# A change to a kernel

A Trainium2 kernel in raw Bass. Each change is traced through the code before it is run; then its result is given, and at the end why.

## The inputs

From the reference program:

~~~python
kernel_name = 'mk_xattn_ffn_d1_seqx_r8_34cb50'
~~~

The reference program's inputs, by name, type and shape:

~~~text
x: float32 [4, 256, 256]
ctx_1024: float32 [4, 256, 128]
L0_xattn_in_proj_w: float32 [256, 128]
L0_xattn_conv_w: float32 [256, 4]
L0_xattn_conv_b: float32 [256]
L0_xattn_x_proj_w: float32 [40, 256]
L0_xattn_dt_proj_w: float32 [256, 8]
L0_xattn_dt_proj_b: float32 [256]
L0_xattn_A_log: float32 [256, 16]
L0_xattn_D: float32 [256]
L0_ffn_gate_w: float32 [1024, 256]
L0_ffn_gate_b: float32 [1024]
L0_ffn_val_w: float32 [1024, 256]
L0_ffn_val_b: float32 [1024]
L0_ffn_out_w: float32 [256, 1024]
L0_ffn_out_b: float32 [256]
~~~

## The kernel

This version passes the check below. Parts that the changes do not touch are left out, as marked.

~~~python
from contextlib import ExitStack
import concourse.bass as bass
from concourse import mybir
F32 = mybir.dt.float32
BF16 = mybir.dt.bfloat16
I32 = mybir.dt.int32
ALU = mybir.AluOpType
ACT = mybir.ActivationFunctionType
AX = mybir.AxisListType
P = 128
B, L, DM, DI = 4, 256, 128, 256
G, BG = 2, 2
EH, LB = DI // P, L // P
NS, DR, TAPS = 16, 8, 4
GT = BG * LB
W = BG * L
HID = 4 * DI
HT = HID // P
BANK = 512
CH = HID // BANK
MAGIC = 12582912.0
RSQRT_SEED = float(0x5F3759DF)
EPS = 1e-5
FLOOR = 1e-5
QMAX = 127.0
NDR = 3
NST = 3
NWS = 4
UNITS = NS * EH
CROW = P
BIAS_AT = (20, 21, 25, 26, 30, 31)
SPLIT = 96
def work_tiles():
    order = ["ctx0", "conv0", "conv1", "xproj", "dtw", "xc00", "xc01", "proj0", "pre00", "pre01",
             "ctx1", "xc10", "xc11", "z0", "z1", "z2", "z3", "proj1", "pre10", "pre11", "wsum"]
    order += [f"w{m}{k}" for m in "gvo" for k in range(4)]
    for g in range(G):
        order += [f"acol{g}", f"q{g}0", f"q{g}1"]
        order += [f"gate{g}{t}{c}" for t in range(GT) for c in range(CH)]
        order += [f"val{g}{t}{c}" for t in range(GT) for c in range(CH)]
        for t in range(GT):
            order += [f"gt{g}{t}{k}" for k in range(CH)] + [f"out{g}{t}"]
    return {name: (i % 2, i // 2) for i, name in enumerate(order)}
def block_program(nc, x, ctx, in_proj_w, conv_w, conv_b, x_proj_w, dt_proj_w, dt_proj_b, A_log, D,
                  gate_w, gate_b, val_w, val_b, out_w, out_b, out):
    TILE = work_tiles()
    stack = ExitStack()
    with stack:
        def sb(name, shape, dt=F32):
            return stack.enter_context(nc.sbuf_tensor(name, shape, dt))
        def pb(name, shape, dt=F32):
            return stack.enter_context(nc.psum_tensor(name, shape, dt))
        def sem(name):
            return stack.enter_context(nc.semaphore(name))
        ident = sb("ident", [P, P])
        ones = sb("ones", [P, P])
        pick = sb("pick", [CROW, 2 * NS], BF16)
        sel = sb("sel", [CROW, 2 * NS, P], BF16)
        ctx_in = sb("ctx_in", [P, B * LB, DM])
        x_in = sb("x_in", [P, B * LB, DI])
        inproj = sb("inproj", [P, EH, DM])
        convw = sb("convw", [P, EH, TAPS])
        convb = sb("convb", [P, EH])
        xproj = sb("xproj", [DR + 2 * NS, DI])
        dtw = sb("dtw", [P, EH, DR])
# ... lines 66 to 76 left out
        wtapT = sb("wtapT", [P, TAPS, EH, P])
        ctxT = sb("ctxT", [P, G, BG, L + TAPS - 1])
# ... lines 79 to 81 left out
        proj = sb("proj", [CROW, W])
        split_hi = sb("split_hi", [CROW, W], BF16)
        split_mid = sb("split_mid", [CROW, W], BF16)
        cparts = sb("cparts", [CROW, G, W], BF16)
        bsb = sb("bsb", [P, 2, W])
        pre = sb("pre", [P, 2, W])
        mag = sb("mag", [P, 2, W])
        lnw = sb("lnw", [P, 2, W])
# ... lines 90 to 93 left out
        drive = sb("drive", [P, NDR, EH, W])
        state = sb("state", [P, NST, W])
# ... lines 96 to 99 left out
        xhat = sb("xhat", [P, B * LB, DI])
        szT = sb("szT", [P, G, GT, DI])
        wabs = sb("wabs", [P, 4])
        wgam = sb("wgam", [P, 4])
        wrec = sb("wrec", [P, 4])
        junk = xhat[:].rearrange("p t d -> p (t d)")
        gwT = sb("gwT", [P, 2, HID], BF16)
        vwT = sb("vwT", [P, 2, HID], BF16)
        owT = sb("owT", [P, HT, DI], BF16)
        grow = sb("grow", [SPLIT, HID], BF16)
        vrow = sb("vrow", [SPLIT, HID], BF16)
        bpart = wtapT[:].rearrange("p k h e -> p (k h e)").bitcast(BF16)[0:SPLIT].rearrange("p (m n) -> p m n", m=2)
# ... lines 112 to 117 left out
        acol = sb("acol", [SPLIT, W], BF16)
        qT = sb("qT", [P, 2, W], BF16)
        gv = wstage[:, 0:2].rearrange("p a b -> p (a b)").rearrange("p (t h) -> p t h", t=GT)
        gT = sb("gT", [P, 2, HT, P], BF16)
        fin = wtap[:].rearrange("p k h e -> p (k h e)").rearrange("p (t d) -> p t d", t=GT)
        work = [pb(f"work{i}", [P, BANK]) for i in range(2)]
        decay = [pb(f"decay{i}", [P, BANK]) for i in range(2)]
        bwide = pb("bwide", [P, BANK])
        cwide = pb("cwide", [P, BANK])
        ysum = pb("ysum", [P, GT, DI])
        s_first, s_small = sem("in_proj_and_taps_loaded"), sem("small_inputs_loaded")
        s_ctx = [sem(f"ctx_loaded{g}") for g in range(G)]
        s_x = [sem(f"x_loaded{g}") for g in range(G)]
        s_w, s_bias = sem("weights_loaded"), sem("biases_loaded")
        s_out = sem("out_stored")
        s_pool, s_dve, s_act = sem("pool_chain"), sem("dve_chain"), sem("act_chain")
        s_ident, s_const = sem("ident_ready"), sem("constants_ready")
        full = [sem(f"work_full{i}") for i in range(2)]
        read = [sem(f"work_read{i}") for i in range(2)]
        s_wtap = sem("wtap_ready")
        s_xhat = sem("xhat_ready")
        s_cparts = sem("cparts_ready")
# ... lines 140 to 142 left out
        s_decay = sem("decay_ready")
        s_forget = sem("first_decays_zero")
        s_sel = sem("selector_ready")
        s_bwide, s_bsb = sem("bwide_ready"), sem("bsb_ready")
        s_drive = sem("drive_ready")
        s_scan = sem("scan_done")
        s_cwide = sem("cwide_ready")
        s_wst = sem("wstate_ready")
# ... lines 151 to 159 left out
        def wait_full(eng, name):
            bank, k = TILE[name]
            eng.wait_ge(full[bank], k + 1)
            return work[bank]
        def release(ins, name):
            ins.then_inc(read[TILE[name][0]], 1)
        def wait_read(eng, name):
            bank, k = TILE[name]
            eng.wait_ge(read[bank], k + 1)
        @block.sync
        def _(sp):
# ... lines 171 to 180 left out
            row = lambda v, n: v.rearrange("(a n) -> a n", a=1).to_broadcast([n, v.shape[0]])
            sp.dma_start(gbias[:], row(gate_b, SPLIT)).then_inc(s_bias, 16)
            sp.dma_start(vbias[:], row(val_b, SPLIT)).then_inc(s_bias, 16)
            sp.dma_start(obias[:], row(out_b, P)).then_inc(s_bias, 16)
            out_v = out.rearrange("b (c p) d -> p (b c) d", p=P)
            for k in range(G * GT):
                sp.wait_ge(s_fin, k + 1)
                sp.dma_start(out_v[:, k], fin[:, k % GT]).then_inc(s_out, 16)
            sp.wait_ge(s_out, 16 * G * GT)
        @block.gpsimd
        def _(pool):
            done = [0]
            def link(ins):
                done[0] += 1
                ins.then_inc(s_pool, 1)
                pool.wait_ge(s_pool, done[0])
# ... lines 197 to 201 left out
            link(nc.gpsimd.memset(pick[:], 0.0))
            for j in range(1, 4):
                link(nc.gpsimd.affine_select(out=pick[:], in_=pick[:], compare_op=ALU.not_equal, fill=1.0,
                                             base=-32 * j, pattern=[[-1, 2 * NS]], channel_multiplier=1))
            nc.gpsimd.memset(ones[:], 1.0)
            nc.gpsimd.memset(apart[:], 0.0)
            nc.gpsimd.memset(cparts[:], 0.0).then_inc(s_const, 1)
            def skip_terms(g):
                for eh in range(EH):
# ... lines 211 to 215 left out
            def scan_drive(m):
                if m % NS == 0:
                    pool.wait_ge(s_du, EH * (m // NS + 1))
                pool.wait_ge(s_bsb, m + 1)
                if m >= NDR:
                    pool.wait_ge(s_scan, EH * (m - NDR + 1))
                nc.gpsimd.tensor_tensor(drive[:, m % NDR], du[:, m // NS],
                                        bsb[:, m % 2].unsqueeze(1).to_broadcast([P, EH, W]),
                                        ALU.mult).then_inc(s_drive, 1)
            def scale_biases():
                pool.wait_ge(s_bias, 48)
                pool.wait_ge(s_wrec, 1)
                for m, v in enumerate((gbias, vbias)):
                    nc.gpsimd.tensor_scalar(v[:], v[:], wrec[0:SPLIT, m:m + 1], 1.0,
                                            ALU.mult, ALU.mult).then_inc(s_bpool, 1)
            def bias_rest(k):
                for m, v in enumerate((gbias, vbias)):
                    pool.wait_ge(s_bact, 2 * k + m + 1)
                    nc.gpsimd.tensor_tensor(v[:], v[:], bpart[:, m], ALU.subtract).then_inc(s_bpool, 1)
            def residual(g):
                pool.wait_ge(s_x1, g + 1)
                if g:
                    pool.wait_ge(s_fin, GT * g)
                for t in range(GT):
                    last = nc.gpsimd.tensor_tensor(x1b[:, t], x1[:, t], obias[:], ALU.add)
                last.then_inc(s_x1b, 1)
            for g in range(G):
                for n in range(NS):
                    scan_drive(g * NS + n)
                    if g == 0 and n == 4:
                        skip_terms(1)
                    if g == 0 and n == 8:
                        scale_biases()
                    if g == 0 and n == 12:
                        bias_rest(0)
                    if g == 0 and n == 14:
                        bias_rest(1)
                    if g == 1 and n == 2:
                        residual(0)
            residual(1)
        @block.scalar
        def _(act):
            done = [0]
            def link(ins):
                done[0] += 1
                ins.then_inc(s_act, 1)
                act.wait_ge(s_act, done[0])
# ... lines 263 to 274 left out
                release(nc.scalar.activation(wtapT[:, 2 * k:2 * k + 2].rearrange("p k h e -> p (k h e)"), t[:],
                                             ACT.Copy), f"conv{k}")
            act.wait_ge(s_const, 1)
            nc.scalar.activation(sel[:], pick[:].unsqueeze(2).to_broadcast([CROW, 2 * NS, P]),
                                 ACT.Copy).then_inc(s_sel, 1)
            t = wait_full(act, "xproj")
            v = t[:, 0:EH * 64].rearrange("p (h k) -> p h k", h=EH)
            for j in range(1, 4):
# ... lines 283 to 286 left out
            def channels(g):
                for eh in range(EH):
                    t = wait_full(act, f"xc{g}{eh}")
                    release(nc.scalar.activation(u[:, g, eh], t[:], ACT.Silu, bias=convb[:, eh:eh + 1]), f"xc{g}{eh}")
            def projections(g):
                t = wait_full(act, f"proj{g}")
                if g:
                    act.wait_ge(s_cparts, g)
                release(nc.scalar.activation(proj[:], t[0:CROW, :], ACT.Copy), f"proj{g}")
            def pre_delta(g, eh):
                t = wait_full(act, f"pre{g}{eh}")
                if g:
                    act.wait_ge(s_du, EH * (g - 1) + eh + 1)
                nc.scalar.activation(mag[:, eh], t[:], ACT.Abs, bias=dtb[:, eh:eh + 1])
                release(nc.scalar.activation(pre[:, eh], t[:], ACT.Identity, bias=dtb[:, eh:eh + 1]), f"pre{g}{eh}")
            def exp_ln(g, eh):
                wait_read(act, f"pre{g}{eh}")
                link(nc.scalar.activation(mag[:, eh], mag[:, eh], ACT.Exp, scale=-1.0))
                nc.scalar.activation(lnw[:, eh], mag[:, eh], ACT.Ln, bias=1.0).then_inc(s_expln, 1)
            def spread_b(m):
                act.wait_ge(s_bwide, m + 1)
                if m >= 2:
                    act.wait_ge(s_drive, m - 1)
                nc.scalar.activation(bsb[:, m % 2], bwide[:], ACT.Copy).then_inc(s_bsb, 1)
            def gates(k):
                t = wait_full(act, f"z{k}")
                g, b = divmod(k, BG)
                release(nc.scalar.activation(szT[:, g, b * LB:(b + 1) * LB].rearrange("p c e -> p (c e)"), t[:],
                                             ACT.Silu), f"z{k}")
            def decays(i):
# ... lines 317 to 319 left out
                    act.wait_ge(s_du, EH * g + eh + 1)
                if i == 0:
                    act.wait_ge(s_forget, 1)
                if i >= 2:
                    act.wait_ge(s_scan, i - 1)
                v = decay[i % 2][:].rearrange("p (b l) -> p b l", b=BG)
                d = delta[:, g, eh].rearrange("p (b l) -> p b l", b=BG)
                nc.scalar.activation(v[:, :, 1:L], d[:, :, 1:L], ACT.Exp,
                                     scale=aneg[:, eh, n:n + 1]).then_inc(s_decay, 1)
            def weight_sum(m):
                if m == 0:
                    act.wait_ge(s_w, 48)
                else:
                    act.wait_ge(s_wabs, m)
                nc.scalar.activation(junk, (gw, vw, ow)[m].rearrange("p a b -> p (a b)"), ACT.Abs,
                                     accum_out=wabs[:, m:m + 1]).then_inc(s_wabs, 1)
            def weight_round(m):
                act.wait_ge(s_wrec, 1)
                v = (gw, vw, ow)[m].rearrange("p a b -> p (a b)")
                nc.scalar.activation(v, v, ACT.Copy, bias=MAGIC, scale=wrec[:, m:m + 1]).then_inc(s_wmag, 1)
# ... lines 340 to 364 left out
            def ffn_silu(g, t, c):
                name = f"gate{g}{t}{c}"
                bank = wait_full(act, name)
                if t == 0 and c == 0:
                    act.wait_ge(s_deq, g + 1)
                release(nc.scalar.activation(gv[:, t, c * BANK:(c + 1) * BANK], bank[:], ACT.Silu,
                                             scale=gam[:, 2, t:t + 1]), name)
            def ffn_hidden(g, step):
                t, k = divmod(step, 3)
                if k == CH:
                    return
                name = f"gt{g}{t}{k}"
                bank = wait_full(act, name)
                release(nc.scalar.activation(gT[:, t % 2, 4 * k:4 * k + 4].rearrange("p h t -> p (h t)"), bank[:],
                                             ACT.Copy, bias=-MAGIC), name)
            act.wait_ge(s_small, 16 * 6)
            channels(0)
            projections(0)
# ... lines 383 to 386 left out
            link(nc.scalar.activation(aneg[:], aneg[:], ACT.Copy, scale=-1.0))
            exp_ln(0, 0)
            exp_ln(0, 1)
            spread_b(0)
            spread_b(1)
            for j in range(UNITS):
                decays(j)
                if j == 1:
                    channels(1)
                    for k in range(B):
                        gates(k)
                    spread_b(2)
                if j % EH == 0 and j:
                    spread_b(j // EH + 2)
                if j == 6:
                    projections(1)
                if j == 8:
                    pre_delta(1, 0)
                if j == 9:
                    exp_ln(1, 0)
                if j == 10:
                    pre_delta(1, 1)
                if j == 11:
                    exp_ln(1, 1)
                if j in (4, 5, 7):
                    weight_sum(min(j - 4, 2))
                if j in (15, 16, 17):
                    weight_round(j - 15)
                if 20 <= j < 32:
                    weight_rows((j - 20) // 4, (j - 20) % 4)
                if j in BIAS_AT:
                    bias_part(*divmod(BIAS_AT.index(j), 2))
            for j in range(UNITS):
                decays(UNITS + j)
                if j % EH == 0 and UNITS + j < 2 * UNITS - 2 * EH:
                    spread_b((UNITS + j) // EH + 2)
                if j == 2:
                    ffn_columns(0)
                if j == 6:
                    for k in range(GT * CH):
                        ffn_silu(0, k // CH, k % CH)
                if 17 <= j < 29:
                    ffn_hidden(0, j - 17)
            ffn_columns(1)
            for k in range(GT * CH):
                ffn_silu(1, k // CH, k % CH)
            for k in range(12):
                ffn_hidden(1, k)
        @block.vector
        def _(dve):
            done = [0]
            def link(ins):
                done[0] += 1
                ins.then_inc(s_dve, 1)
                dve.wait_ge(s_dve, done[0])
# ... lines 442 to 473 left out
            def context(g):
                t = wait_full(dve, f"ctx{g}")
                release(nc.vector.tensor_copy(ctxT[:, g, :, TAPS - 1:],
                                              t[:].rearrange("p (b l) -> p b l", b=BG)), f"ctx{g}")
# ... lines 478 to 499 left out
            def scan(i):
                dve.wait_ge(s_decay, i + 1)
                dve.wait_ge(s_drive, i // EH + 1)
                if i >= NST:
                    dve.wait_ge(s_wst, i - NST + 1)
                nc.vector.tensor_tensor_scan(state[:, i % NST], decay[i % 2][:], drive[:, i // EH % NDR, i % EH], 0.0,
                                             ALU.mult, ALU.add).then_inc(s_scan, 1)
            def weigh(i):
                dve.wait_ge(s_scan, i + 1)
                dve.wait_ge(s_cwide, i // EH + 1)
                if i >= NWS:
                    dve.wait_ge(s_ysum, i - NWS + 1)
                nc.vector.tensor_tensor(wstate[:, i % NWS], state[:, i % NST], cwide[:],
                                        ALU.mult).then_inc(s_wst, 1)
# ... lines 514 to 527 left out
            def weight_scales():
                t = wait_full(dve, "wsum")
                release(nc.vector.tensor_scalar(wgam[:, 0:3], t[:, 0:3], 1.0 / (DI * HID), FLOOR, ALU.mult, ALU.max),
                        "wsum")
                wait_read(dve, "wsum")
                nc.vector.reciprocal(wrec[:, 0:3], wgam[:, 0:3]).then_inc(s_wrec, 1)
            def clip_weights(m):
                dve.wait_ge(s_wmag, m + 1)
                v = wstage[:, m]
                nc.vector.tensor_scalar(v, v, MAGIC + 1.0, MAGIC - 1.0, ALU.min, ALU.max).then_inc(s_wclip, 1)
# ... lines 538 to 563 left out
            def ffn_value(g, t, c):
                name = f"val{g}{t}{c}"
                bank = wait_full(dve, name)
                wait_read(dve, f"gate{g}{t}{c}")
                v = gv[:, t, c * BANK:(c + 1) * BANK]
                release(nc.vector.scalar_tensor_tensor(v, bank[:], gam[:, 3, t:t + 1], v, ALU.mult, ALU.mult), name)
# ... lines 570 to 590 left out
            deltas(0, 0)
            deltas(0, 1)
            context(1)
            for j in range(UNITS):
                scan(j)
                if j:
                    weigh(j - 1)
                if j == 8:
                    split_c(1)
                if j in (11, 13):
                    deltas(1, (j - 11) // 2)
                if j == 12:
                    weight_scales()
                if j in (17, 19, 21):
                    clip_weights((j - 17) // 2)
            weigh(UNITS - 1)
            for j in range(UNITS):
                scan(UNITS + j)
                if j:
                    weigh(UNITS + j - 1)
                if j == 0:
                    gate_and_add(0)
                    ffn_input(0)
                if 9 <= j < 17:
                    t, c = divmod(j - 9, CH)
                    ffn_value(0, t, c)
                    if c == CH - 1:
                        ffn_quantise(0, t)
                if j >= 20 and j % 3 == 2:
                    ffn_output(0, (j - 20) // 3)
            weigh(2 * UNITS - 1)
            gate_and_add(1)
            ffn_input(1)
            for t in range(GT):
                for c in range(CH):
                    ffn_value(1, t, c)
                ffn_quantise(1, t)
            for t in range(GT):
                ffn_output(1, t)
        @block.tensor
        def _(pe):
            def work_tile(name):
                bank, k = TILE[name]
                if k:
                    pe.wait_ge(read[bank], k)
                return work[bank]
            def fill(ins, name):
                ins.then_inc(full[TILE[name][0]], 1)
            def turn(dst, src, **flags):
                return nc.tensor.matmul(dst, lhsT=src, rhs=ident[0:src.shape[0], 0:src.shape[0]], start=True,
                                        stop=True, is_transpose=True, **flags)
            def context(g):
                name = f"ctx{g}"
                t = work_tile(name)
                pe.wait_ge(s_ctx[g], 16)
                for k in range(GT):
                    last = turn(t[:, k * P:(k + 1) * P], ctx_in[:, g * GT + k])
                fill(last, name)
# ... lines 649 to 661 left out
            t = work_tile("xproj")
# ... lines 663 to 665 left out
            t = work_tile("dtw")
# ... lines 667 to 669 left out
            def convolve(g):
                if g == 0:
                    pe.wait_ge(s_const, 1)
                    wait_read(pe, "conv1")
                wait_read(pe, f"ctx{g}")
                for eh in range(EH):
                    name = f"xc{g}{eh}"
                    t = work_tile(name)
                    for k in range(TAPS):
                        last = nc.tensor.matmul(t[:], lhsT=wtapT[:, k, eh], rhs=ctxT[:, g, :, k:k + L],
                                                start=k == 0, stop=k == TAPS - 1)
                    fill(last, name)
            def project(g):
                name = f"proj{g}"
# ... lines 684 to 707 left out
            def add_to_y(src, g, eh, start):
                for k in range(GT):
                    last = nc.tensor.matmul(ysum[:, k, eh * P:(eh + 1) * P], lhsT=src[:, k * P:(k + 1) * P],
                                            rhs=ident[:], start=start and k % LB == 0, stop=True,
                                            is_transpose=True, skip_group_check=True)
                return last
            def skips(g):
                if g:
                    pe.wait_ge(s_gated, g)
                for eh in range(EH):
                    pe.wait_ge(s_skip, EH * g + eh + 1)
                    add_to_y(skip[:, g, eh], g, eh, eh == 0)
            def spread_b(m):
                if m % NS == 0:
                    pe.wait_ge(s_cparts, m // NS + 1)
                if m == 0:
                    pe.wait_ge(s_sel, 1)
                if m:
                    pe.wait_ge(s_bsb, m)
                nc.tensor.matmul(bwide[:], lhsT=sel[:, m % NS], rhs=cparts[:, m // NS], start=True,
                                 stop=True).then_inc(s_bwide, 1)
            def spread_c(m):
                if m:
                    pe.wait_ge(s_wst, EH * m)
                nc.tensor.matmul(cwide[:], lhsT=sel[:, NS + m % NS], rhs=cparts[:, m // NS], start=True,
                                 stop=True).then_inc(s_cwide, 1)
            def sum_step(i):
                g, j = divmod(i, UNITS)
                pe.wait_ge(s_wst, i + 1)
                add_to_y(wstate[:, i % NWS], g, j % EH, False).then_inc(s_ysum, 1)
            def scan_step(i):
                m = i // EH
                if i % EH == 0 and m + 2 < G * NS:
                    spread_b(m + 2)
                if i % EH == 0 and m:
                    spread_c(m)
                if i == UNITS + 1:
                    skips(1)
                if i:
                    sum_step(i - 1)
            def weight_sum():
                t = work_tile("wsum")
                pe.wait_ge(s_wabs, 3)
                fill(nc.tensor.matmul(t[:, 0:3], lhsT=ones[:], rhs=wabs[:, 0:3], start=True, stop=True), "wsum")
            def weight_rows(m, k):
# ... lines 753 to 799 left out
            def ffn_output(g, t):
                name = f"out{g}{t}"
                bank = work_tile(name)
                wait_read(pe, f"gt{g}{t}{CH - 1}")
                for h in range(HT):
                    last = nc.tensor.matmul(bank[:, 0:DI], lhsT=gT[:, t % 2, h], rhs=owT[:, h], start=h == 0,
                                            stop=h == HT - 1)
                fill(last, name)
            def ffn_step(g, j):
                if j == 2:
                    ffn_columns(g)
                if j == 5:
                    ffn_product(g, 0, 0, "gate")
                    ffn_product(g, 0, 1, "gate")
                if j == 6:
                    for k in range(2, GT * CH):
                        ffn_product(g, k // CH, k % CH, "gate")
                if 8 <= j < 16:
                    ffn_product(g, (j - 8) // CH, j % CH, "val")
                if 16 <= j < 28:
                    t, k = divmod(j - 16, 3)
                    if k < 2:
                        ffn_hidden(g, t, k)
                    else:
                        ffn_output(g, t)
            convolve(0)
            project(0)
            pre_delta(0, 0)
            pre_delta(0, 1)
            context(1)
            spread_b(0)
            spread_c(0)
            spread_b(1)
            convolve(1)
            for k in range(B):
                gates(k)
            skips(0)
            for j in range(UNITS):
                scan_step(j)
                if j == 4:
                    project(1)
                if j in (6, 7):
                    pre_delta(1, j - 6)
                if j == 9:
                    weight_sum()
                if 19 <= j < 31:
                    weight_rows((j - 19) // 4, (j - 19) % 4)
            for j in range(UNITS):
                scan_step(UNITS + j)
                ffn_step(0, j)
            sum_step(2 * UNITS - 1)
            for j in range(2, UNITS):
                ffn_step(1, j)
_INS = ["x", "ctx_1024", "L0_xattn_in_proj_w", "L0_xattn_conv_w", "L0_xattn_conv_b", "L0_xattn_x_proj_w",
        "L0_xattn_dt_proj_w", "L0_xattn_dt_proj_b", "L0_xattn_A_log", "L0_xattn_D", "L0_ffn_gate_w",
        "L0_ffn_gate_b", "L0_ffn_val_w", "L0_ffn_val_b", "L0_ffn_out_w", "L0_ffn_out_b"]
def kernel(**inputs):
# ... lines 857 to 861 left out
    for name in _INS:
        a = np.ascontiguousarray(inputs[name])
        arrays[f"in_{name}"] = a
        args.append(nc.dram_tensor(f"in_{name}", a.shape, mybir.dt.from_np(a.dtype), kind="ExternalInput").ap())
    args.append(nc.dram_tensor("out_0", (B, L, DI), F32, kind="ExternalOutput").ap())
# ... lines 867 to 870 left out
~~~

## The check

Each version is built for the chip and then run in the instruction-level simulator with its race detector on. The run must end, and the outputs must be finite and agree with the reference within bounds. A version can fail by a data race, a semaphore race, a deadlock, NaN or inf, wrong values, a read of memory that it has not written, or a refusal by the build. The simulator fills memory that was never written with NaN and refuses most reads of bytes that still belong to an earlier tile. The race detector takes semaphore waits and drains, with what follows from them, as order. Queue order serves between TensorE's matmuls and transposes, except in the row-tile case below; on another engine it does not order a compute instruction's write after an earlier compute instruction's read, whatever the distance. It also counts as data races, when nothing orders them, two engines on one PSUM bank and 32-partition quadrant, reads included; two matmuls from different row tiles of one tiling mode into one bank and quadrant; and two Pool instructions in which different Q7 cores both read or both write the same 16 partitions, the cores being counted from each operand's start partition. A wait on an engine's compute instruction covers its earlier compute instructions. Most reads of SBUF or PSUM bytes last written under another tensor's name are refused, padding included.

## Change 1, to the kernel above

~~~diff
--- before.py
+++ after.py
@@ -24,23 +24,44 @@
 FLOOR = 1e-5
 QMAX = 127.0
 NDR = 3
+ND = 3
+NB = 2
+NBB = 3
+PERIOD = 7
 NST = 3
 NWS = 4
 UNITS = NS * EH
 CROW = P
-BIAS_AT = (20, 21, 25, 26, 30, 31)
+ACT_WSUM = (3, 5, 7)
+ACT_ROUND = (18, 22, 24)
+ACT_BIAS = (21, 23, 29, 31, 33, 35)
+POOL_BIAS = (13, 17)
+DVE_CLIP = (20, 24, 27)
+PE_ROWS = (26, 27, 28, 29, 31, 33)
+ACT_ROWS = (28, 29, 30, 31, 34, 36)
+PE_GATES, ACT_GATES = (17, 23), (20, 26)
+FFN0 = 38
 SPLIT = 96
 def work_tiles():
-    order = ["ctx0", "conv0", "conv1", "xproj", "dtw", "xc00", "xc01", "proj0", "pre00", "pre01",
-             "ctx1", "xc10", "xc11", "z0", "z1", "z2", "z3", "proj1", "pre10", "pre11", "wsum"]
-    order += [f"w{m}{k}" for m in "gvo" for k in range(4)]
+    first = ["ctx0", "conv0", "conv1", "xproj", "dtw", "xc00", "xc01", "proj0", "pre00", "pre01", "ctx1"]
+    scans = [f"xc1{eh}" for eh in range(EH)] + ["proj1", "wsum", "pre10", "pre11", "z0", "z1", "z2", "z3"]
+    scans += [f"w{m}{k}" for m in "gvo" for k in range(4)]
+    last = []
     for g in range(G):
-        order += [f"acol{g}", f"q{g}0", f"q{g}1"]
-        order += [f"gate{g}{t}{c}" for t in range(GT) for c in range(CH)]
-        order += [f"val{g}{t}{c}" for t in range(GT) for c in range(CH)]
-        for t in range(GT):
-            order += [f"gt{g}{t}{k}" for k in range(CH)] + [f"out{g}{t}"]
-    return {name: (i % 2, i // 2) for i, name in enumerate(order)}
+        part = [f"acol{g}", f"q{g}0", f"q{g}1"]
+        for t in range(GT + g):
+            if t < GT:
+                part += [f"gate{g}{t}{c}" for c in range(CH)] + [f"val{g}{t}{c}" for c in range(CH)]
+            if t >= g:
+                part += [f"gt{g}{t - g}{k}" for k in range(CH)] + [f"out{g}{t - g}"]
+        scans, last = (scans + part, last) if g == 0 else (scans, part)
+    tiles, used = {}, [0] * 8
+    for names, banks in ((first, (0, 1, 2, 3)), (scans, (0, 1)), (last, (0, 1, 4, 5, 6, 7))):
+        for i, name in enumerate(names):
+            bank = banks[i % len(banks)]
+            tiles[name] = (bank, used[bank])
+            used[bank] += 1
+    return tiles
 def block_program(nc, x, ctx, in_proj_w, conv_w, conv_b, x_proj_w, dt_proj_w, dt_proj_b, A_log, D,
                   gate_w, gate_b, val_w, val_b, out_w, out_b, out):
     TILE = work_tiles()
@@ -54,8 +75,8 @@
             return stack.enter_context(nc.semaphore(name))
         ident = sb("ident", [P, P])
         ones = sb("ones", [P, P])
-        pick = sb("pick", [CROW, 2 * NS], BF16)
-        sel = sb("sel", [CROW, 2 * NS, P], BF16)
+        pick = sb("pick", [CROW, NS], BF16)
+        sel = sb("sel", [CROW, NS, P], BF16)
         ctx_in = sb("ctx_in", [P, B * LB, DM])
         x_in = sb("x_in", [P, B * LB, DI])
         inproj = sb("inproj", [P, EH, DM])
@@ -83,7 +104,7 @@
         split_hi = sb("split_hi", [CROW, W], BF16)
         split_mid = sb("split_mid", [CROW, W], BF16)
         cparts = sb("cparts", [CROW, G, W], BF16)
-        bsb = sb("bsb", [P, 2, W])
+        ball = sb("ball", [P, NBB, NB, W])
         pre = sb("pre", [P, 2, W])
         mag = sb("mag", [P, 2, W])
         lnw = sb("lnw", [P, 2, W])
@@ -102,10 +123,11 @@
         wabs = sb("wabs", [P, 4])
         wgam = sb("wgam", [P, 4])
         wrec = sb("wrec", [P, 4])
-        junk = xhat[:].rearrange("p t d -> p (t d)")
-        gwT = sb("gwT", [P, 2, HID], BF16)
-        vwT = sb("vwT", [P, 2, HID], BF16)
-        owT = sb("owT", [P, HT, DI], BF16)
+        ternary = sb("ternary", [P, 3, HT * DI], BF16)
+        gwT = ternary[:, 0].rearrange("p (d n) -> p d n", d=2)
+        vwT = ternary[:, 1].rearrange("p (d n) -> p d n", d=2)
+        owT = ternary[:, 2].rearrange("p (h d) -> p h d", h=HT)
+        junk = ternary[:].rearrange("p m n -> p (m n)").bitcast(F32)[:, 0:HT * DI]
         grow = sb("grow", [SPLIT, HID], BF16)
         vrow = sb("vrow", [SPLIT, HID], BF16)
         bpart = wtapT[:].rearrange("p k h e -> p (k h e)").bitcast(BF16)[0:SPLIT].rearrange("p (m n) -> p m n", m=2)
@@ -121,10 +143,13 @@
         gT = sb("gT", [P, 2, HT, P], BF16)
         fin = wtap[:].rearrange("p k h e -> p (k h e)").rearrange("p (t d) -> p t d", t=GT)
         work = [pb(f"work{i}", [P, BANK]) for i in range(2)]
-        decay = [pb(f"decay{i}", [P, BANK]) for i in range(2)]
-        bwide = pb("bwide", [P, BANK])
+        decay = [pb(f"decay{i}", [P, BANK]) for i in range(ND)]
         cwide = pb("cwide", [P, BANK])
         ysum = pb("ysum", [P, GT, DI])
+        yflat = ysum[:].rearrange("p t e -> p (t e)")
+        banks = [work[0][:], work[1][:], yflat[:, 0:BANK], yflat[:, BANK:2 * BANK],
+                 decay[0][:], decay[1][:], decay[2][:], cwide[:]]
+        b_rows = nc.dram_tensor("b_rows", (G * NS, W), F32, kind="Internal").ap()
         s_first, s_small = sem("in_proj_and_taps_loaded"), sem("small_inputs_loaded")
         s_ctx = [sem(f"ctx_loaded{g}") for g in range(G)]
         s_x = [sem(f"x_loaded{g}") for g in range(G)]
@@ -132,8 +157,8 @@
         s_out = sem("out_stored")
         s_pool, s_dve, s_act = sem("pool_chain"), sem("dve_chain"), sem("act_chain")
         s_ident, s_const = sem("ident_ready"), sem("constants_ready")
-        full = [sem(f"work_full{i}") for i in range(2)]
-        read = [sem(f"work_read{i}") for i in range(2)]
+        full = [sem(f"bank_full{i}") for i in range(8)]
+        read = [sem(f"bank_read{i}") for i in range(8)]
         s_wtap = sem("wtap_ready")
         s_xhat = sem("xhat_ready")
         s_cparts = sem("cparts_ready")
@@ -143,7 +168,8 @@
         s_decay = sem("decay_ready")
         s_forget = sem("first_decays_zero")
         s_sel = sem("selector_ready")
-        s_bwide, s_bsb = sem("bwide_ready"), sem("bsb_ready")
+        s_bstored = sem("b_rows_stored")
+        s_ball = [sem(f"b_loaded{i}") for i in range(NBB)]
         s_drive = sem("drive_ready")
         s_scan = sem("scan_done")
         s_cwide = sem("cwide_ready")
@@ -160,7 +186,7 @@
         def wait_full(eng, name):
             bank, k = TILE[name]
             eng.wait_ge(full[bank], k + 1)
-            return work[bank]
+            return banks[bank]
         def release(ins, name):
             ins.then_inc(read[TILE[name][0]], 1)
         def wait_read(eng, name):
@@ -182,6 +208,15 @@
             sp.dma_start(gbias[:], row(gate_b, SPLIT)).then_inc(s_bias, 16)
             sp.dma_start(vbias[:], row(val_b, SPLIT)).then_inc(s_bias, 16)
             sp.dma_start(obias[:], row(out_b, P)).then_inc(s_bias, 16)
+            for g in range(G):
+                wait_read(sp, f"proj{g}")
+                sp.dma_start(b_rows[g * NS:(g + 1) * NS], proj[32:32 + NS]).then_inc(s_bstored, 16)
+                sp.wait_ge(s_bstored, 16 * (g + 1))
+                for c in range(g * NS // NB, (g + 1) * NS // NB):
+                    if c >= NBB:
+                        sp.wait_ge(s_drive, NB * (c - NBB + 1))
+                    rows = b_rows[c * NB:(c + 1) * NB].rearrange("(a n) w -> a n w", a=1).to_broadcast([P, NB, W])
+                    sp.dma_start(ball[:, c % NBB], rows).then_inc(s_ball[c % NBB], 16)
             out_v = out.rearrange("b (c p) d -> p (b c) d", p=P)
             for k in range(G * GT):
                 sp.wait_ge(s_fin, k + 1)
@@ -202,7 +237,7 @@
             link(nc.gpsimd.memset(pick[:], 0.0))
             for j in range(1, 4):
                 link(nc.gpsimd.affine_select(out=pick[:], in_=pick[:], compare_op=ALU.not_equal, fill=1.0,
-                                             base=-32 * j, pattern=[[-1, 2 * NS]], channel_multiplier=1))
+                                             base=-32 * j - NS, pattern=[[-1, NS]], channel_multiplier=1))
             nc.gpsimd.memset(ones[:], 1.0)
             nc.gpsimd.memset(apart[:], 0.0)
             nc.gpsimd.memset(cparts[:], 0.0).then_inc(s_const, 1)
@@ -216,11 +251,12 @@
             def scan_drive(m):
                 if m % NS == 0:
                     pool.wait_ge(s_du, EH * (m // NS + 1))
-                pool.wait_ge(s_bsb, m + 1)
+                c = m // NB
+                pool.wait_ge(s_ball[c % NBB], 16 * (c // NBB + 1))
                 if m >= NDR:
                     pool.wait_ge(s_scan, EH * (m - NDR + 1))
                 nc.gpsimd.tensor_tensor(drive[:, m % NDR], du[:, m // NS],
-                                        bsb[:, m % 2].unsqueeze(1).to_broadcast([P, EH, W]),
+                                        ball[:, c % NBB, m % NB].unsqueeze(1).to_broadcast([P, EH, W]),
                                         ALU.mult).then_inc(s_drive, 1)
             def scale_biases():
                 pool.wait_ge(s_bias, 48)
@@ -242,14 +278,12 @@
             for g in range(G):
                 for n in range(NS):
                     scan_drive(g * NS + n)
-                    if g == 0 and n == 4:
+                    if g == 0 and n == 9:
                         skip_terms(1)
                     if g == 0 and n == 8:
                         scale_biases()
-                    if g == 0 and n == 12:
-                        bias_rest(0)
-                    if g == 0 and n == 14:
-                        bias_rest(1)
+                    if g * NS + n in POOL_BIAS:
+                        bias_rest(POOL_BIAS.index(g * NS + n))
                     if g == 1 and n == 2:
                         residual(0)
             residual(1)
@@ -275,7 +309,7 @@
                 release(nc.scalar.activation(wtapT[:, 2 * k:2 * k + 2].rearrange("p k h e -> p (k h e)"), t[:],
                                              ACT.Copy), f"conv{k}")
             act.wait_ge(s_const, 1)
-            nc.scalar.activation(sel[:], pick[:].unsqueeze(2).to_broadcast([CROW, 2 * NS, P]),
+            nc.scalar.activation(sel[:], pick[:].unsqueeze(2).to_broadcast([CROW, NS, P]),
                                  ACT.Copy).then_inc(s_sel, 1)
             t = wait_full(act, "xproj")
             v = t[:, 0:EH * 64].rearrange("p (h k) -> p h k", h=EH)
@@ -292,6 +326,7 @@
                 t = wait_full(act, f"proj{g}")
                 if g:
                     act.wait_ge(s_cparts, g)
+                    act.wait_ge(s_bstored, 16 * g)
                 release(nc.scalar.activation(proj[:], t[0:CROW, :], ACT.Copy), f"proj{g}")
             def pre_delta(g, eh):
                 t = wait_full(act, f"pre{g}{eh}")
@@ -303,11 +338,6 @@
                 wait_read(act, f"pre{g}{eh}")
                 link(nc.scalar.activation(mag[:, eh], mag[:, eh], ACT.Exp, scale=-1.0))
                 nc.scalar.activation(lnw[:, eh], mag[:, eh], ACT.Ln, bias=1.0).then_inc(s_expln, 1)
-            def spread_b(m):
-                act.wait_ge(s_bwide, m + 1)
-                if m >= 2:
-                    act.wait_ge(s_drive, m - 1)
-                nc.scalar.activation(bsb[:, m % 2], bwide[:], ACT.Copy).then_inc(s_bsb, 1)
             def gates(k):
                 t = wait_full(act, f"z{k}")
                 g, b = divmod(k, BG)
@@ -320,9 +350,9 @@
                     act.wait_ge(s_du, EH * g + eh + 1)
                 if i == 0:
                     act.wait_ge(s_forget, 1)
-                if i >= 2:
-                    act.wait_ge(s_scan, i - 1)
-                v = decay[i % 2][:].rearrange("p (b l) -> p b l", b=BG)
+                if i >= ND:
+                    act.wait_ge(s_scan, i - ND + 1)
+                v = decay[i % ND][:].rearrange("p (b l) -> p b l", b=BG)
                 d = delta[:, g, eh].rearrange("p (b l) -> p b l", b=BG)
                 nc.scalar.activation(v[:, :, 1:L], d[:, :, 1:L], ACT.Exp,
                                      scale=aneg[:, eh, n:n + 1]).then_inc(s_decay, 1)
@@ -369,14 +399,12 @@
                     act.wait_ge(s_deq, g + 1)
                 release(nc.scalar.activation(gv[:, t, c * BANK:(c + 1) * BANK], bank[:], ACT.Silu,
                                              scale=gam[:, 2, t:t + 1]), name)
-            def ffn_hidden(g, step):
-                t, k = divmod(step, 3)
-                if k == CH:
-                    return
-                name = f"gt{g}{t}{k}"
-                bank = wait_full(act, name)
-                release(nc.scalar.activation(gT[:, t % 2, 4 * k:4 * k + 4].rearrange("p h t -> p (h t)"), bank[:],
-                                             ACT.Copy, bias=-MAGIC), name)
+            def ffn_hidden(g, t):
+                for k in range(CH):
+                    name = f"gt{g}{t}{k}"
+                    bank = wait_full(act, name)
+                    release(nc.scalar.activation(gT[:, t % 2, 4 * k:4 * k + 4].rearrange("p h t -> p (h t)"), bank[:],
+                                                 ACT.Copy, bias=-MAGIC), name)
             act.wait_ge(s_small, 16 * 6)
             channels(0)
             projections(0)
@@ -387,51 +415,45 @@
             link(nc.scalar.activation(aneg[:], aneg[:], ACT.Copy, scale=-1.0))
             exp_ln(0, 0)
             exp_ln(0, 1)
-            spread_b(0)
-            spread_b(1)
-            for j in range(UNITS):
-                decays(j)
-                if j == 1:
+            for i in range(G * UNITS):
+                decays(i)
+                if i in ACT_WSUM:
+                    weight_sum(ACT_WSUM.index(i))
+                if i == 10:
                     channels(1)
-                    for k in range(B):
-                        gates(k)
-                    spread_b(2)
-                if j % EH == 0 and j:
-                    spread_b(j // EH + 2)
-                if j == 6:
+                if i == 13:
                     projections(1)
-                if j == 8:
-                    pre_delta(1, 0)
-                if j == 9:
-                    exp_ln(1, 0)
-                if j == 10:
-                    pre_delta(1, 1)
-                if j == 11:
-                    exp_ln(1, 1)
-                if j in (4, 5, 7):
-                    weight_sum(min(j - 4, 2))
-                if j in (15, 16, 17):
-                    weight_round(j - 15)
-                if 20 <= j < 32:
-                    weight_rows((j - 20) // 4, (j - 20) % 4)
-                if j in BIAS_AT:
-                    bias_part(*divmod(BIAS_AT.index(j), 2))
-            for j in range(UNITS):
-                decays(UNITS + j)
-                if j % EH == 0 and UNITS + j < 2 * UNITS - 2 * EH:
-                    spread_b((UNITS + j) // EH + 2)
-                if j == 2:
+                if i in (15, 16):
+                    pre_delta(1, i - 15)
+                if i in (16, 17):
+                    exp_ln(1, i - 16)
+                if i in ACT_ROUND:
+                    weight_round(ACT_ROUND.index(i))
+                if i in ACT_GATES:
+                    for k in range(2):
+                        gates(2 * ACT_GATES.index(i) + k)
+                if i in ACT_ROWS:
+                    for k in range(2):
+                        weight_rows(*divmod(2 * ACT_ROWS.index(i) + k, 4))
+                if i in ACT_BIAS:
+                    bias_part(*divmod(ACT_BIAS.index(i), 2))
+                if i == FFN0 + 2:
                     ffn_columns(0)
-                if j == 6:
-                    for k in range(GT * CH):
-                        ffn_silu(0, k // CH, k % CH)
-                if 17 <= j < 29:
-                    ffn_hidden(0, j - 17)
+                t, k = divmod(i - FFN0 - 3, PERIOD)
+                if t >= 0 and k == 0:
+                    for c in range(CH):
+                        ffn_silu(0, t, c)
+                t, k = divmod(i - FFN0 - 9, PERIOD)
+                if t >= 0 and k == 0:
+                    ffn_hidden(0, t)
+            ffn_hidden(0, GT - 1)
             ffn_columns(1)
-            for k in range(GT * CH):
-                ffn_silu(1, k // CH, k % CH)
-            for k in range(12):
-                ffn_hidden(1, k)
+            for t in range(GT + 1):
+                if t < GT:
+                    for c in range(CH):
+                        ffn_silu(1, t, c)
+                if t:
+                    ffn_hidden(1, t - 1)
         @block.vector
         def _(dve):
             done = [0]
@@ -502,7 +524,7 @@
                 dve.wait_ge(s_drive, i // EH + 1)
                 if i >= NST:
                     dve.wait_ge(s_wst, i - NST + 1)
-                nc.vector.tensor_tensor_scan(state[:, i % NST], decay[i % 2][:], drive[:, i // EH % NDR, i % EH], 0.0,
+                nc.vector.tensor_tensor_scan(state[:, i % NST], decay[i % ND][:], drive[:, i // EH % NDR, i % EH], 0.0,
                                              ALU.mult, ALU.add).then_inc(s_scan, 1)
             def weigh(i):
                 dve.wait_ge(s_scan, i + 1)
@@ -591,49 +613,50 @@
             deltas(0, 0)
             deltas(0, 1)
             context(1)
-            for j in range(UNITS):
-                scan(j)
-                if j:
-                    weigh(j - 1)
-                if j == 8:
+            for i in range(G * UNITS):
+                scan(i)
+                if i:
+                    weigh(i - 1)
+                if i == 13:
+                    weight_scales()
+                if i == 16:
                     split_c(1)
-                if j in (11, 13):
-                    deltas(1, (j - 11) // 2)
-                if j == 12:
-                    weight_scales()
-                if j in (17, 19, 21):
-                    clip_weights((j - 17) // 2)
-            weigh(UNITS - 1)
-            for j in range(UNITS):
-                scan(UNITS + j)
-                if j:
-                    weigh(UNITS + j - 1)
-                if j == 0:
+                if i in (18, 20):
+                    deltas(1, (i - 18) // 2)
+                if i in DVE_CLIP:
+                    clip_weights(DVE_CLIP.index(i))
+                if i == UNITS + 1:
                     gate_and_add(0)
+                if i == UNITS + 3:
                     ffn_input(0)
-                if 9 <= j < 17:
-                    t, c = divmod(j - 9, CH)
-                    ffn_value(0, t, c)
-                    if c == CH - 1:
-                        ffn_quantise(0, t)
-                if j >= 20 and j % 3 == 2:
-                    ffn_output(0, (j - 20) // 3)
+                t, k = divmod(i - FFN0 - 1, PERIOD)
+                if 0 <= t < GT - 1 and k in (4, 5):
+                    ffn_value(0, t, k - 4)
+                if 0 <= t < GT - 1 and k == 5:
+                    ffn_quantise(0, t)
+                if t > 0 and k == 1:
+                    ffn_output(0, t - 1)
             weigh(2 * UNITS - 1)
+            for c in range(CH):
+                ffn_value(0, GT - 1, c)
+            ffn_quantise(0, GT - 1)
             gate_and_add(1)
+            ffn_output(0, GT - 1)
             ffn_input(1)
-            for t in range(GT):
-                for c in range(CH):
-                    ffn_value(1, t, c)
-                ffn_quantise(1, t)
-            for t in range(GT):
-                ffn_output(1, t)
+            for t in range(GT + 1):
+                if t < GT:
+                    for c in range(CH):
+                        ffn_value(1, t, c)
+                    ffn_quantise(1, t)
+                if t:
+                    ffn_output(1, t - 1)
         @block.tensor
         def _(pe):
             def work_tile(name):
                 bank, k = TILE[name]
                 if k:
                     pe.wait_ge(read[bank], k)
-                return work[bank]
+                return banks[bank]
             def fill(ins, name):
                 ins.then_inc(full[TILE[name][0]], 1)
             def turn(dst, src, **flags):
@@ -673,11 +696,16 @@
                     wait_read(pe, "conv1")
                 wait_read(pe, f"ctx{g}")
                 for eh in range(EH):
-                    name = f"xc{g}{eh}"
-                    t = work_tile(name)
                     for k in range(TAPS):
-                        last = nc.tensor.matmul(t[:], lhsT=wtapT[:, k, eh], rhs=ctxT[:, g, :, k:k + L],
-                                                start=k == 0, stop=k == TAPS - 1)
+                        convolve_tap(g, eh, k)
+            def convolve_tap(g, eh, k):
+                name = f"xc{g}{eh}"
+                t = banks[TILE[name][0]]
+                if k == 0:
+                    work_tile(name)
+                last = nc.tensor.matmul(t[:], lhsT=wtapT[:, k, eh], rhs=ctxT[:, g, :, k:k + L],
+                                        start=k == 0, stop=k == TAPS - 1)
+                if k == TAPS - 1:
                     fill(last, name)
             def project(g):
                 name = f"proj{g}"
@@ -717,19 +745,14 @@
                 for eh in range(EH):
                     pe.wait_ge(s_skip, EH * g + eh + 1)
                     add_to_y(skip[:, g, eh], g, eh, eh == 0)
-            def spread_b(m):
+            def spread_c(m):
                 if m % NS == 0:
                     pe.wait_ge(s_cparts, m // NS + 1)
                 if m == 0:
                     pe.wait_ge(s_sel, 1)
-                if m:
-                    pe.wait_ge(s_bsb, m)
-                nc.tensor.matmul(bwide[:], lhsT=sel[:, m % NS], rhs=cparts[:, m // NS], start=True,
-                                 stop=True).then_inc(s_bwide, 1)
-            def spread_c(m):
-                if m:
+                else:
                     pe.wait_ge(s_wst, EH * m)
-                nc.tensor.matmul(cwide[:], lhsT=sel[:, NS + m % NS], rhs=cparts[:, m // NS], start=True,
+                nc.tensor.matmul(cwide[:], lhsT=sel[:, m % NS], rhs=cparts[:, m // NS], start=True,
                                  stop=True).then_inc(s_cwide, 1)
             def sum_step(i):
                 g, j = divmod(i, UNITS)
@@ -737,14 +760,12 @@
                 add_to_y(wstate[:, i % NWS], g, j % EH, False).then_inc(s_ysum, 1)
             def scan_step(i):
                 m = i // EH
-                if i % EH == 0 and m + 2 < G * NS:
-                    spread_b(m + 2)
                 if i % EH == 0 and m:
                     spread_c(m)
-                if i == UNITS + 1:
+                if i == UNITS + 2:
                     skips(1)
-                if i:
-                    sum_step(i - 1)
+                if i > 1:
+                    sum_step(i - 2)
             def weight_sum():
                 t = work_tile("wsum")
                 pe.wait_ge(s_wabs, 3)
@@ -805,51 +826,61 @@
                     last = nc.tensor.matmul(bank[:, 0:DI], lhsT=gT[:, t % 2, h], rhs=owT[:, h], start=h == 0,
                                             stop=h == HT - 1)
                 fill(last, name)
-            def ffn_step(g, j):
-                if j == 2:
-                    ffn_columns(g)
-                if j == 5:
-                    ffn_product(g, 0, 0, "gate")
-                    ffn_product(g, 0, 1, "gate")
-                if j == 6:
-                    for k in range(2, GT * CH):
-                        ffn_product(g, k // CH, k % CH, "gate")
-                if 8 <= j < 16:
-                    ffn_product(g, (j - 8) // CH, j % CH, "val")
-                if 16 <= j < 28:
-                    t, k = divmod(j - 16, 3)
-                    if k < 2:
-                        ffn_hidden(g, t, k)
-                    else:
-                        ffn_output(g, t)
+            def ffn_products(g, t, kind):
+                for c in range(CH):
+                    ffn_product(g, t, c, kind)
+            def ffn_turn(g, t):
+                for k in range(CH):
+                    ffn_hidden(g, t, k)
             convolve(0)
             project(0)
             pre_delta(0, 0)
             pre_delta(0, 1)
             context(1)
-            spread_b(0)
             spread_c(0)
-            spread_b(1)
-            convolve(1)
-            for k in range(B):
-                gates(k)
+            for name in ("proj0", "ctx1"):
+                wait_read(pe, name)
             skips(0)
-            for j in range(UNITS):
-                scan_step(j)
-                if j == 4:
+            for i in range(G * UNITS):
+                scan_step(i)
+                if i < EH * TAPS:
+                    convolve_tap(1, *divmod(i, TAPS))
+                if i == 11:
                     project(1)
-                if j in (6, 7):
-                    pre_delta(1, j - 6)
-                if j == 9:
+                if i == 12:
                     weight_sum()
-                if 19 <= j < 31:
-                    weight_rows((j - 19) // 4, (j - 19) % 4)
-            for j in range(UNITS):
-                scan_step(UNITS + j)
-                ffn_step(0, j)
+                if i in (13, 14):
+                    pre_delta(1, i - 13)
+                if i in PE_GATES:
+                    for k in range(2):
+                        gates(2 * PE_GATES.index(i) + k)
+                if i in PE_ROWS:
+                    for k in range(2):
+                        weight_rows(*divmod(2 * PE_ROWS.index(i) + k, 4))
+                if i == FFN0:
+                    ffn_columns(0)
+                t, k = divmod(i - FFN0 - 1, PERIOD)
+                if t > 0 and k == 0:
+                    ffn_output(0, t - 1)
+                if t >= 0 and k == 0:
+                    ffn_products(0, t, "gate")
+                if t >= 0 and k == 3:
+                    ffn_products(0, t, "val")
+                if t >= 0 and k == 6:
+                    ffn_turn(0, t)
+            sum_step(2 * UNITS - 2)
             sum_step(2 * UNITS - 1)
-            for j in range(2, UNITS):
-                ffn_step(1, j)
+            ffn_turn(0, GT - 1)
+            ffn_output(0, GT - 1)
+            pe.wait_ge(s_wst, 2 * UNITS)
+            ffn_columns(1)
+            for t in range(GT + 1):
+                if t < GT:
+                    ffn_products(1, t, "gate")
+                    ffn_products(1, t, "val")
+                if t:
+                    ffn_turn(1, t - 1)
+                    ffn_output(1, t - 1)
 _INS = ["x", "ctx_1024", "L0_xattn_in_proj_w", "L0_xattn_conv_w", "L0_xattn_conv_b", "L0_xattn_x_proj_w",
         "L0_xattn_dt_proj_w", "L0_xattn_dt_proj_b", "L0_xattn_A_log", "L0_xattn_D", "L0_ffn_gate_w",
         "L0_ffn_gate_b", "L0_ffn_val_w", "L0_ffn_val_b", "L0_ffn_out_w", "L0_ffn_out_b"]
~~~

### Trace

**Step 1. The hunks, in order.**
- Constants: ND=3, NB=2, NBB=3, PERIOD=7, FFN0=38 and new turn tables. `work_tiles` splits the names over banks (0-3), then (0,1), then (0,1,4-7).
- `pick` and `sel` are halved. `bsb` becomes `ball` [P,3,2,W]. `ternary` holds gwT, vwT and owT, and `junk` moves into it.
- PSUM: `decay` has three banks, `bwide` is gone, `banks` lists all eight. DRAM gains `b_rows`.
- Semaphores: `full` and `read` number 8 each. `s_bstored` and `s_ball[3]` replace `s_bwide` and `s_bsb`.
- SP stores proj rows 32:48 and loads broadcasts. Pool reads `ball`, selects C rows, and moves its skip and bias turns.
- ACT drops `spread_b`, waits `s_bstored`, uses `decay[i % ND]`, and is rescheduled. DVE is rescheduled.
- PE convolves group 1 tap by tap, sums two units late, and reschedules the FFN.

**Step 2. Space and operands.** PSUM is work 2 + decay 3 + cwide 1 + ysum 2 = 8 banks. SBUF changes by +8192 (`ball`) −4096 (`sel`) −32 (`pick`) = +4064 bytes per partition, and `ternary` equals the old three at 12288. The full total cannot be formed because declarations are left out. `junk` needs 2048 fp32; `ternary` holds 3072. Semaphores grow by 14. Only SP's DMAs touch `b_rows`, and no DMA touches PSUM.

**Step 3. Selector.** The fill lands where p − 32j − 16 − col = 0, so p = 32j+16+col: the rows that old columns 16-31 picked. B state n was at p = 32j+n, so for j=1 `proj[32:32 + NS]` is the B block, now as plain fp32. `split_c` is partly left out; whether it alters proj is not settled by printed lines.

**Step 4. B path.** proj0 is tile (3,1), so SP waits read[3]≥2, ACT's copy. It stores, waits `s_bstored`≥16, then loads; the Trainium skill's DMA page asks for that full-completion wait between dependent DMAs. Loads c=0,1,2 go free; c=3 waits `s_drive`≥2, so drives 0 and 1 have read slot 0; c=7 waits 10; c=15 waits 26. Each value is NB·(c−2), the end of chunk c−3. Pool m=6 is c=3 and waits `s_ball[0]`≥32; m=31 is c=15, slot 0, and waits 96. Each slot has one load in flight, so counts do not mix. Can ACT overwrite proj during the store? `act.wait_ge(s_bstored, 16 * g)` closes it.

**Step 5. Bank counts.** The first list gives bank 0 ctx0, dtw, pre00; bank 1 conv0, xc00, pre01; bank 2 conv1, xc01, ctx1; bank 3 xproj, proj0. Then xc10=(0,3), xc11=(1,3), proj1=(0,4), wsum=(1,4), pre10=(0,5), pre11=(1,5), z0=(0,6). PE issues taps at i=0-7, project 11, wsum 12, pre 13-14, gates 17 and 23, rows 26-33: the same order. Different engines increment one `read`, but tile k+1 is filled only after `read`≥k+1, so the increments are ordered.

**Step 6. ysum reused as banks 2 and 3.** Could `skips(0)` hit an unread tile? The last users are ctx1 and proj0, both waited for in `for name in ("proj0", "ctx1")`. The same ctx1 wait replaces `wait_read` inside `convolve(1)`. The start flags on k=0 and k=2 clear each bank's bits.

**Step 7. Scan rings.** `decays(3)` waits `s_scan`≥1, freeing decay[0]; `decays(63)` waits 61, so scan 60 is done. Column 0 of decay[2] depends on the initial memset behind `s_forget`, which is in left-out lines. `weigh(i)` waits `s_ysum`≥i−3, freeing wstate slot i%4. With the later sums, weigh(36) needs 33, given by sum_step(32) at PE i=34. `spread_c(16)` waits both `s_cparts`≥2 and `s_wst`≥32.

**Step 8. Group boundary.** sum_step(31) runs at PE i=33, before that turn's weight rows. DVE `gate_and_add(0)` comes at i=33, and PE `skips(1)` at i=34 waits `s_gated` before sum_step(32). DVE's weigh(32) needs cwide count 17, from PE i=32. No cycle arises.

**Step 9. Weights and biases.** Junk writes occur at ACT 3, 5, 7; wsum is PE 12, DVE 13. Pool waits `s_wrec` after drive 8, while DVE 13 needs only 7 drives. Rounds at 18, 22, 24 precede clips at 20, 24, 27. Does `gwT` writing race with `junk`? The chain wabs → wsum → wrec → wmag → wclip → rows orders it. Pool after drive 13 waits for ACT 23; after drive 17 for ACT 31; neither needs a later drive. bpart overlays wtapT, whose last tap is covered by `channels(1)` at ACT 10.

**Step 10. FFN group 0.** PE gates run at 39, 46, 53, 60, vals at 42, 49, 56, 63, turns at 45, 52, 59, outputs at 46, 53, 60. ACT silu runs at 41, 48, 55, 62 and hidden at 47, 54, 61. DVE values run from 43, 50, 57 and outputs at 47, 54, 61. Tight place: PE 46 waits ACT 47, whose decays need `s_scan`≥45, then needs DVE 47 to read out00. DVE 47 needs cwide 24, issued at the start of PE 46, and `s_ysum`≥43, from PE 44. It proceeds. The t=3 remainder follows each loop in matching order.

**Step 11. Tail.** Banks 4-7 start at count 0, so `work_tile` gives no wait. `pe.wait_ge(s_wst, 2 * UNITS)` covers every weigh and scan, hence all cwide and decay reads. gt11 (bank 1) needs out10 read; DVE reads it before value 2. out11 (bank 4) needs gate120, and ACT runs silu 2 before hidden 1. gT slots: each turn's fill follows output t−2 on PE, and the Trainium skill's PSUM page says matmuls complete in program order.

**Step 12. Group 0 end against group 1 start.** `gate_and_add(1)` precedes `ffn_output(0, GT - 1)`. `residual(1)` still waits `s_fin`≥4, so x1b survives. gam is refilled by `ffn_input(1)` after that output. The bodies, and the q-tile waits of `ffn_product`, are partly left out.

**Step 13. Weighing.** No printed line yields a fault. The riskiest new access is PE's first write into decay and cwide banks as work tiles, closed by `pe.wait_ge(s_wst, 2 * UNITS)`; next is the ball slot reuse, closed by the `s_drive` wait. The residue is the hidden memset of decay[2], hidden waits and the unsummed space. A pass is forecast.

Verdict before the run: it passes the check (chance of passing: 80 in 100).

### Result

The version passed the check.

## Why change 1 passed

A near version deadlocked:

~~~text
DeadlockException: Deadlock detected!
simulate(): machine quiescent with 14 timeline(s) still parked — deadlock:
  Core 0: PE waits for ACT, ACT waits for PE.
  Core 0: PE is stuck at I-2317 (EventSemaphore, just before kernel.py:660): bank_read0 (Sem122) is 27 and must be >= 28. ACT I-567 (Activation, kernel.py:406) would add 1, but ACT is stuck at it; 7 more instructions would add to it.
  Core 0: ACT is stuck at I-567 (Activation, kernel.py:406): bank_full0 (Sem114) is 28 and must be >= 29. PE I-2321 (Matmult, kernel.py:660) would add 1
~~~

From that version to this one:

~~~diff
--- before.py
+++ after.py
@@ -631,11 +631,14 @@
                     ffn_input(0)
                 t, k = divmod(i - FFN0 - 1, PERIOD)
-                if t >= 0 and k in (4, 5):
+                if 0 <= t < GT - 1 and k in (4, 5):
                     ffn_value(0, t, k - 4)
-                if t >= 0 and k == 5:
+                if 0 <= t < GT - 1 and k == 5:
                     ffn_quantise(0, t)
                 if t > 0 and k == 1:
                     ffn_output(0, t - 1)
             weigh(2 * UNITS - 1)
+            for c in range(CH):
+                ffn_value(0, GT - 1, c)
+            ffn_quantise(0, GT - 1)
             gate_and_add(1)
             ffn_output(0, GT - 1)
~~~

The easiest place to break is the last FFN tile of group 0 on DVE. In the loop, `t, k = divmod(i - FFN0 - 1, PERIOD)` gives t=3, k=3 at the last trip, i=63. Values and quantise need k = 4 and 5, which would be i=64 and 65. PE still issues the `val` products of t=3 at i=63, so the loop alone never reads them. The lines after `weigh(2 * UNITS - 1)` do: `ffn_value(0, GT - 1, c)` and `ffn_quantise(0, GT - 1)`.

The near version lacked those lines. Its loop test `t >= 0 and k in (4, 5)` was equally silent for t=3, so the narrower bound changes nothing.

In the scans list `val030` is index 48, tile (0,27), and `gt030` is index 50, tile (0,28). With `val030` unread, bank_read0 stays at 27, while `pe.wait_ge(read[bank], k)` for `gt030` needs 28. ACT in `ffn_hidden(0, GT - 1)` needs bank_full0 at 29, which only that turn supplies. These are the message's counts.

The rule comes from the code: every tile of a bank must be released before the next is filled.

The trace in hindsight. The forecast was right. Step 10 decided it: its last listed DVE values start at 57 (the second is at 58) while PE's vals reach 63, and "The t=3 remainder follows each loop in matching order" covers the missing pair. It did not say that the loop stops at k=3, nor count bank 0 at `gt030`; step 13 ranked other accesses as riskier. Steps 5, 7, 9 and 11 recount correctly. Steps 3, 7 and 12 rested on left-out lines: `split_c` and proj, the first column of decay[2], and the bodies around `gam` and `ffn_product`. The pass settles these for the simulator, and the space total for the build; no chip run shows them.

To carry over. When a software-pipelined schedule with a period is fitted into a fixed number of loop trips, compute each engine's last (t, k) and check that every tile left over is both filled and released after the loop. Then compare the release count of its bank with the next tile's wait.
